# A change to a kernel

A Trainium2 kernel in raw Bass. Each change is traced through the code before it is run; then its result is given, and at the end why.

## The inputs

From the reference program:

~~~python
kernel_name = 'mk_flamingo_gated_d2_seqx_r2_a54e1a'
~~~

The reference program's inputs, by name, type and shape:

~~~text
x: float32 [8, 224, 512]
ctx_1024: float32 [8, 750, 512]
mask_BxSxS2_bf1: bool [8, 224, 750]
g_xattn: float32 [2]
g_ffn: float32 [2]
L0_xattn_Wq: float32 [512, 512]
L0_xattn_Wk: float32 [512, 512]
L0_xattn_Wv: float32 [512, 512]
L0_xattn_Wo: float32 [512, 512]
L0_ffn_w1: float32 [2048, 512]
L0_ffn_conv_w: float32 [2048, 1, 3]
L0_ffn_conv_b: float32 [2048]
L0_ffn_w2: float32 [512, 2048]
L1_xattn_Wq: float32 [512, 512]
L1_xattn_Wkv: float32 [512, 1024]
L1_xattn_Wo: float32 [512, 512]
L1_ffn_w_gate: float32 [1408, 512]
L1_ffn_w_up: float32 [1408, 512]
L1_ffn_w_down: float32 [512, 1408]
~~~

## The kernel

This version passes the check below. Parts that the changes do not touch are left out, as marked.

~~~python
from contextlib import ExitStack
import concourse.bass as bass
from concourse import mybir
F32 = mybir.dt.float32
BF16 = mybir.dt.bfloat16
I32 = mybir.dt.int32
U8 = mybir.dt.uint8
ALU = mybir.AluOpType
ACT = mybir.ActivationFunctionType
AX = mybir.AxisListType
P = 128
B, S, D, M = 8, 224, 512, 750
HALF = S // 2
KC = D // P
# ... lines 15 to 17 left out
EPS = 1e-5
MASKED = 2.0 ** 100
SPLIT_TERMS = ((0, 0), (0, 1), (1, 0))
class Chain:
    def __init__(self, eng, sem):
        self.eng, self.sem, self.base, self.k = eng, sem, 0, 0
    def link(self, ins):
        ins.then_inc(self.sem, 1)
        self.k += 1
        self.eng.wait_ge(self.sem, self.base + self.k)
    def enter_loop(self, i, per_turn):
        self.before = self.base + self.k
        self.per_turn = per_turn
        self.base, self.k = i * per_turn + self.before, 0
    def leave_loop(self, turns):
        assert self.k == self.per_turn, ("links in a turn", self.k)
        self.base, self.k = self.before + turns * self.per_turn, 0
def inverse_root(link, v, y, t):
    nc_v = link.nc.vector
    link(nc_v.tensor_scalar(v, v, EPS, None, ALU.add))
    link(nc_v.tensor_scalar(t.bitcast(I32), v.bitcast(I32), 1, None, ALU.logical_shift_right))
    link(nc_v.tensor_scalar(y.bitcast(I32), t.bitcast(I32), -1.0, float(0x5F3759DF), ALU.mult, ALU.add))
    for _ in range(3):
        link(nc_v.scalar_tensor_tensor(t, y, -0.5, y, ALU.mult, ALU.mult))
        link(nc_v.tensor_tensor(t, t, v, ALU.mult))
        link(nc_v.scalar_tensor_tensor(y, t, 1.5, y, ALU.add, ALU.mult))
# ... lines 44 to 49 left out
    def __init__(self, index, parity, last=None):
        self.index, self.parity, self.number = index, parity, last
# ... lines 52 to 59 left out
def cross_attention(nc, tag, x_in, x_out, ctx_t, weights, gate, masks, H):
    DK = D // H
    HC = H // KC
    G = HC // 2
    GROUPS = H // G
    VW = 2 * DK + 1
    scale = float(DK) ** -0.5
    stacked = DK == 32
    H2 = H // 2
    def quarter_units(q, b):
        kq = b + 1 if q < 3 else b + 2
        cc = (q + 1) % KC
# ... lines 72 to 84 left out
        if (b + 1).exists():
            turn = ((0, 1, 2), (3,), (4, 5), ()) if stacked else ((0, 1), (2,), (3, 4, 5), ())
# ... lines 87 to 92 left out
        use = (2, 0) if len(units) <= 2 * HC else (2, 0, 1, 3)
# ... lines 94 to 103 left out
    def prologue_steps(b):
        steps = [("X", 0, b), ("X", 1, b)]
        for cc in range(KC):
            steps += [("K", (cc, 0), b), ("K", (cc, 1), b), ("Q", cc, b)]
        for h in range(H):
            steps += [("heads", h, b)]
            steps += [("V", j, b) for j in range(NJ) if j * H // NJ == h]
            if h in (H2, H2 + 1):
                steps += [("X", h - H2, b + 1)]
            if h == H2 + 1:
                steps += [("M", 0, b)]
        return steps + [("M", 1, b), ("K", (0, 0), b + 1), ("K", (0, 1), b + 1), ("Q", 0, b + 1)]
    with ExitStack() as ctx:
        def sb(name, shape, dt):
# ... lines 118 to 125 stand in the diff
        k_tmp = sb("k_tmp", [P, 2, 2, M], BF16)
        q_tmp = sb("q_tmp", [P, 2, 2, S], BF16)
        k_st = sb("k_st", [P, 2, 16 * M], BF16)
        q_st = sb("q_st", [P, 2, 16 * S], BF16)
        v_st = sb("v_st", [P, 2, NJ, H, VW], BF16)
        p32 = sb("p32", [P, 2, NJ * S], F32)
        p_hl = sb("p_hl", [P, 2, 2, NJ * S], BF16)
        xin = sb("xin", [HALF, 2, D], F32)
        xn = sb("xn", [HALF, 2, D], F32)
        xnT = sb("xnT", [P, 2, KC, S], BF16)
        stats = sb("stats", [HALF, 2, 6], F32)
        mv = sb("mv", [HALF, 2, 2], F32)
        root = sb("root", [HALF, 7, 2], F32)
        bearer = sb("bearer", [HALF, 2], F32)
# ... lines 140 to 162 left out
        def fresh_queries(bank, k):
            t = bank.rearrange("p (c s) -> p c s", c=KC)
            return t[:, :, 0 if k == 0 else 2 * P - S:P]
        def maxima_banks(b, h, s):
            return (sm, psum[:, 0:2, :], psum[:, 2:4, :])[(2 * h + s) % 3] if b.number == 0 else sm
        w_in = [sem(f"w_in{n}") for n in range(4)]
        g_in, ctx_in, x_in_s, xres_in = sem("g_in"), sem("ctx_in"), sem("x_in"), sem("xres_in")
# ... lines 170 to 175 stand in the diff
        ctx_hi, ctx_split = sem("ctx_hi"), sem("ctx_split")
        xn_ready = sem("xn_ready")
        unit_mm, unit_hi, unit_done = sem("unit_mm"), sem("unit_hi"), sem("unit_done")
        st_ready, exp_done, phi_done, plo_done, pv_done = (
            sem("st_ready"), sem("exp_done"), sem("phi_done"), sem("plo_done"), sem("pv_done"))
        moments, roots = sem("moments"), sem("roots")
        sm_ready, sm_done, o_done = sem("sm_ready"), sem("sm_done"), sem("o_done")
# ... lines 183 to 189 stand in the diff
        class Units:
            def __init__(self, per_row=UBODY):
                self.base, self.k, self.per_row, self.start = 0, 0, per_row, 0
            def next(self):
                self.k += 1
                return self.base + self.k
            def bank(self):
                return banks[:, (self.start + self.k) % 2, :]
            def enter_loop(self, i):
                self.before = self.base + self.k
                self.base, self.k, self.start = self.before + i * (2 * self.per_row), 0, self.before
            def leave_loop(self):
                assert self.k == 2 * self.per_row, (self.k, self.per_row)
                self.base, self.k = self.before + PAIRS * 2 * self.per_row, 0
# ... lines 204 to 227 left out
        if stacked:
# ... lines 229 to 233 left out
        block = ctx.enter_context(nc.Block())
        @block.sync
        def _(sp):
            def load_weights():
                for n in range(4):
                    stage = k_st[:, n // 2, :].bitcast(F32)[:, (n % 2) * KC * D:(n % 2 + 1) * KC * D]
                    sp.dma_start(stage.rearrange("p (c n) -> p c n", c=KC),
# ... lines 241 to 246 stand in the diff
                sp.sem_inc(sp_steps, 1)
            def load_ctx(b, kh):
                at = 0 if b.number == 0 else value(b.index)
                if not (b.number == 0 and kh == 0):
                    sp.wait_ge(ctx_split, value(b.index * 2 + kh))
                    settle()
                sp.dma_start(c32[:, :, :], ctx_t[bass.ds(at, 1), :, :, kh * MK:(kh + 1) * MK].rearrange(
                    "o p c m -> p (o c) m")).then_inc(ctx_in, 16)
            def load_x(b):
                if b.number == 0:
                    at = 0
                else:
                    at = value(b.index)
                    sp.wait_ge(xn_ready, at)
# ... lines 261 to 276 left out
            def load_residual(b):
                at, sent = value(b.index), value(b.index * 32 + 1)
                sp.wait_ge(out_sent, sent)
                settle()
                sp.dma_start(xo[:, :, :], x_in[bass.ds(at, 1), :, :, :].rearrange(
                    "o s p d -> p (o s) d")).then_inc(xres_in, 16)
            def store(b, s, n_done):
                at, n_done = value(b.index), value(n_done)
                sp.wait_ge(unit_done, n_done)
# ... lines 286 to 302 stand in the diff
                    c0 = (0 if stacked else 8) + g * H2
                    dst = q_st[m_row + part:m_row + part + 1, b.parity, c0 * S:(c0 + H2) * S]
                    sp.dma_start(dst.rearrange("o (h s) -> o h s", h=H2),
                                 m_parts[:, g, part, :]).then_inc(m_in[g], 16)
            def after_unit(unit):
# ... lines 308 to 316 stand in the diff
                    store(b, k, n)
            def prologue(b):
                load_x(b + 1)
                load_ctx(b + 1, 0)
                for step in prologue_steps(b):
# ... lines 322 to 325 left out
                    if step == ("M", 1, b):
# ... lines 327 to 341 left out
            row = Item(0, 0, 0)
            load_x(row)
            load_ctx(row, 0)
            load_weights()
            load_ctx(row, 1)
            load_masks(row)
            sp.wait_ge(w_hi, 4)
# ... lines 349 to 356 stand in the diff
        def _(pool):
            chain = Chain(pool, pool_own)
            chain.link(nc.gpsimd.memset(ident[:, :], 0.0))
            nc.gpsimd.affine_select(out=ident[:, :], in_=ident[:, :], compare_op=ALU.not_equal, fill=1.0, base=0,
                                    pattern=[[-1, P]], channel_multiplier=1).then_inc(preset, 1)
            nc.gpsimd.memset(root[:, 4, :], EPS)
            nc.gpsimd.memset(root[:, 5, :], -0.5)
            chain.link(nc.gpsimd.memset(root[:, 6, :], 1.5))
            nc.gpsimd.memset(v_st[:, :, :, :, DK:DK + 1], 1.0).then_inc(preset, 1)
            def row_roots(b):
                v, y, t, half_v, eps, minus_half, three_halves = (root[:, k, :] for k in range(7))
                pool.wait_ge(moments, b.index + 1)
                if b.number != 0:
                    pool.wait_ge(xn_ready, b.index)
# ... lines 371 to 380 left out
                ins.then_inc(roots, 1)
# ... lines 382 to 393 left out
            def quarter(q, b):
                if b.exists():
                    for h in range(q * HC, (q + 1) * HC):
# ... lines 397 to 402 left out
                        nc.gpsimd.tensor_tensor(p_hl[0:MC, h % 2, 1, :], p32[0:MC, h % 2, :],
                                                p_hl[0:MC, h % 2, 0, :], ALU.subtract).then_inc(plo_done, 1)
            walk(pool.Fori, quarter, prologue, lambda i: chain.enter_loop(i, 2 * 9), lambda: chain.leave_loop(PAIRS))
        @block.scalar
        def _(act):
# ... lines 408 to 421 left out
            def mask_bias(b):
                if masks:
                    act.wait_ge(mask_in, (b.index + 1) * 16)
                    if b.number is None or b.number >= 2:
                        act.wait_ge(sm_done, (b.index - 1) * (2 * H))
                    nc.scalar.activation(mask_b[:, b.parity, :, :], mask8[:, :, :], ACT.Copy, scale=MASKED,
                                         bias=-MASKED).then_inc(mask_ready, 1)
            def mask_bias_t(b):
                if masks:
                    act.wait_ge(maskT_in, (b.index + 1) * 16)
                    if b.number is None or b.number >= 2:
                        act.wait_ge(st_ready, b.index * H)
                    nc.scalar.activation(maskT_b[:, b.parity, :, :], maskT8[:, :, :], ACT.Copy, scale=MASKED,
                                         bias=-MASKED).then_inc(mask_ready, 1)
            def unit_hi_part(unit):
                kind, k, b = unit
# ... lines 438 to 444 left out
                if kind == "K":
                    cc, kh = k
                    if b.number is None or b.number > 0 or cc >= 2:
                        moved = b.index + 1 if cc >= 2 else b.index
                        act.wait_ge(st_in[(cc - 2) % KC], moved * (N_ST_DMA * 16))
# ... lines 450 to 452 left out
                elif kind == "V":
                    if k == 0 and (b.number is None or b.number >= 2):
                        act.wait_ge(pv_done, (b.index - 1) * H)
# ... lines 456 to 467 left out
            def exponentials(b, h):
                hd = b.index * H + h
                par = h % 2
                act.wait_ge(st_ready, H + hd + 1)
# ... lines 472 to 521 left out
        def _(dve):
            own = Chain(dve, dve_own)
# ... lines 524 to 526 left out
            def split_weights():
                for n in range(4):
# ... lines 529 to 531 left out
                    nc.vector.tensor_tensor(hl[:, 1, :], stage, hl[:, 0, :], ALU.subtract).then_inc(w_lo, 1)
            def row_moments(b):
# ... lines 534 to 538 left out
                nc.vector.bn_aggr(mv[:, 1, :], stats[:, 1, :]).then_inc(moments, 1)
            def normalise(b):
                dve.wait_ge(roots, b.index + 1)
# ... lines 542 to 544 left out
                ins.then_inc(xn_ready, 1)
            def split_ctx(b, kh):
                cols = slice(kh * MK, (kh + 1) * MK)
                dve.wait_ge(ctx_hi, b.index * 2 + kh + 1)
                nc.vector.tensor_tensor(chl[:, 1, :, cols], c32[:, :, :], chl[:, 0, :, cols],
                                        ALU.subtract).then_inc(ctx_split, 1)
            def unit_lo_part(unit):
                kind, k, b = unit
# ... lines 553 to 556 left out
                if kind == "OP":
                    dve.wait_ge(unit_mm, n)
                    dve.wait_ge(xres_in, (b.index + 1) * 16)
                    nc.vector.scalar_tensor_tensor(xo[:, k, :], bank[0:HALF, :], tg[0:HALF, 0:1], xo[:, k, :],
                                                   ALU.mult, ALU.add).then_inc(unit_done, 1)
                    return
                dve.wait_ge(unit_hi, his.next())
                if kind == "K":
                    cc, kh = k
# ... lines 566 to 606 left out
            def outputs(b, g):
                dve.wait_ge(pv_done, b.index * H + (g + 1) * G)
# ... lines 609 to 613 left out
                nc.vector.tensor_tensor(dst, acc[:, :, :, 0:DK], o_rec[:, :, :].unsqueeze(3).broadcast_to(
                    [P, 2, G, DK]), ALU.mult).then_inc(o_done, 1)
# ... lines 616 to 633 left out
            def quarter(q, b):
# ... lines 635 to 637 left out
                for j in range(HC):
# ... lines 639 to 647 left out
                    if (h - 1) % G == 0:
                        row, done = (b, h - 2) if h >= 2 else (b + -1, H - 2 + h)
# ... lines 650 to 672 left out
        def _(pe):
            units = Units()
            pe.sem_inc(st_ready, H)
# ... lines 676 to 687 left out
            def unit_products(unit):
                kind, k, b = unit
# ... lines 690 to 694 left out
                if kind == "X" and k == 0:
                    pe.wait_ge(xn_ready, b.index + 1)
                if kind == "OT" and k == 0:
                    pe.wait_ge(o_done, (b.index + 1) * GROUPS)
                if kind == "M":
                    pe.wait_ge(sm_done, (b.index * H + (k + 1) * H2) * 2)
                if kind == "OP" and k == 0:
                    pe.wait_ge(unit_done, n - 1)
                elif not (isinstance(n, int) and n <= 2):
                    pe.wait_ge(unit_done, n - 2)
                if kind == "K":
                    cc, kh = k
# ... lines 707 to 728 left out
            def scores_t(b, h):
                hd = b.index * H + h
                if h % HC == 0:
                    pe.wait_ge(st_in[h // HC], (b.index + 1) * (N_ST_DMA * 16))
# ... lines 733 to 748 left out
            def scores(b, h, s):
                if h % HC == 0 and s == 0:
                    pe.wait_ge(st_in[h // HC], (b.index + 1) * (N_ST_DMA * 16))
# ... lines 752 to 764 left out
            def values(b, h):
# ... lines 766 to 768 left out
                if h % G == 0 and not (b.number == 0 and h == 0):
                    pe.wait_ge(o_done, b.index * GROUPS + h // G)
                for s in range(2):
                    c0 = (s * G + h % G) * VW
# ... lines 773 to 788 left out
            def quarter(q, b):
                slots = slots_of(q, b)
                for j in range(HC):
# ... lines 792 to 800 left out
                    if h < 2 and (b + -1).exists():
                        values(b + -1, H - 2 + h)
# ... lines 803 to 807 left out
                        scores(b + 1, h, 1)
                    for unit in slots[4 * j + 3]:
                        unit_products(unit)
# ... lines 811 to 819 stand in the diff
    NG = FC // GC
    RING = 4
    W = F * D // P
    with ExitStack() as ctx:
        def sb(name, shape, dt):
            return ctx.enter_context(nc.sbuf_tensor(f"{tag}_{name}", shape, dt))
        def pb(name, shape, dt=F32):
            return ctx.enter_context(nc.psum_tensor(f"{tag}_{name}", shape, dt))
        def sem(name):
            return ctx.enter_context(nc.semaphore(f"{tag}_{name}"))
        w32 = sb("w32", [P, 2, W], F32)
        w1q = sb("w1q", [P, KC, F], BF16)
# ... lines 832 to 843 left out
        xin = sb("xin", [HALF, 2, D], F32)
        xn = sb("xn", [HALF, 2, D], F32)
        xq = sb("xq", [HALF, 2, D], BF16)
        stats = sb("stats", [HALF, 2, 6], F32)
        mv = sb("mv", [HALF, 2, 2], F32)
        root = sb("root", [HALF, 3, 2], F32)
# ... lines 850 to 870 left out
        up = pb("up", [P, 2, 512])
# ... lines 872 to 876 left out
        w_in = [[sem(f"w_in{n}_{q}") for q in range(4)] for n in range(2)]
        small_in, x_in_s, xres_in, out_sent = sem("small_in"), sem("x_in"), sem("xres_in"), sem("out_sent")
# ... lines 879 to 881 left out
        xn_ready, xq_ready, xT_ready, xqT_ready, dB_mm, dB_ready = (
            sem("xn_ready"), sem("xq_ready"), sem("xT_ready"), sem("xqT_ready"), sem("dB_mm"), sem("dB_ready"))
# ... lines 884 to 888 left out
        h_scaled, hq_ready, down_ready, y_ready = sem("h_scaled"), sem("hq_ready"), sem("down_ready"), sem("y_ready")
        dve_own, pool_own = sem("dve_own"), sem("pool_own")
        QH = FC // 2
        def turns(engine_loop, turn, enter=None, leave=None):
            turn(0, 0)
            with engine_loop(0, (B - 2) // 2) as i:
                if enter:
                    enter(i)
                for n in range(2):
                    turn(i * 2 + (1 + n), 1 - n)
            if leave:
                leave()
            turn(B - 1, 1)
            turn(B, 0)
        def in_range(b):
            return not isinstance(b, int) or 0 <= b < B
        def quantise_weight(engine, own, n, wq, cols=slice(0, W)):
# ... lines 906 to 912 left out
        def _(sp):
            sp.dma_start(xin[:, :, :], x_in[0:1, :, :, :].rearrange("o s p d -> p (o s) d")).then_inc(x_in_s, 16)
            sp.dma_start(cw[:, :, :], conv_w).then_inc(small_in, 16)
            sp.dma_start(cb[:, :], conv_b).then_inc(small_in, 16)
            sp.dma_start(g_sb[:, :], gate.partition_broadcast(P)).then_inc(small_in, 16)
# ... lines 918 to 924 left out
            def turn(b, par):
                if in_range(b + 1):
                    sp.wait_ge(xn_ready, b + 1)
# ... lines 928 to 934 left out
                sp.dma_start(xres[:, :, :], x_in[bass.ds(b - 1, 1), :, :, :].rearrange(
                    "o s p d -> p (o s) d")).then_inc(xres_in, 16)
                for s in range(2):
                    sp.wait_ge(y_ready, (b - 1) * 2 + s + 2)
                    sp.sem_inc(sp_steps, 1)
                    sp.dma_start(x_out[bass.ds(b - 1, 1), s:s + 1, :, :].rearrange("o s p d -> p (o s d)"),
                                 xo[:, s, :]).then_inc(out_sent, 16)
            turns(sp.Fori, turn)
# ... lines 943 to 948 stand in the diff
            pool.wait_ge(preset, 2)
            nc.gpsimd.affine_select(out=ident[:, :], in_=ident[:, :], compare_op=ALU.not_equal, fill=1.0, base=0,
                                    pattern=[[-1, P]], channel_multiplier=1).then_inc(preset, 1)
# ... lines 952 to 959 left out
            def turn(b, par):
                if in_range(b - 1):
                    pool.wait_ge(sB_ready, b)
                    for q in range(2):
                        part = h[:, 1 - par, q * QH:(q + 1) * QH, :]
                        nc.gpsimd.tensor_tensor(part, part, sB[:, :].unsqueeze(1).broadcast_to([P, QH, S]),
                                                ALU.mult).then_inc(h_scaled, 1)
            turns(pool.Fori, turn)
        @block.scalar
        def _(act):
# ... lines 970 to 986 left out
            def turn(b, par):
                for g in range(NG if in_range(b) else 0):
# ... lines 989 to 992 left out
                    for c in range(GC):
                        ch = g * GC + c
                        src = conv[:, g % 2, c * S:(c + 1) * S]
# ... lines 996 to 1011 left out
        def _(dve):
            own = Chain(dve, dve_own)
# ... lines 1014 to 1024 left out
            def normalise(b):
# ... lines 1026 to 1028 left out
                ins.then_inc(xn_ready, 1)
                dve.wait_ge(xn_ready, b + 1)
                link(nc.vector.tensor_reduce(amax[:, :], xn[:, :, :], AX.X, ALU.max, apply_absolute_value=True))
                link(nc.vector.tensor_scalar(amax[:, :], amax[:, :], 1e-5, None, ALU.max))
            def quantise(b):
# ... lines 1034 to 1039 left out
                nc.vector.tensor_scalar(xq[:, :, :], xn[:, :, :], -ROUND, None, ALU.add).then_inc(xq_ready, 1)
# ... lines 1041 to 1049 left out
            for n in range(2):
# ... lines 1051 to 1055 left out
                nc.vector.tensor_reduce(w_sum[:, n:n + 1], part_sums[:, :], AX.X, ALU.add).then_inc(sums_ready, 1)
# ... lines 1057 to 1059 left out
                nc.vector.reciprocal(w_scale[:, n:n + 1], w_mean[:, n:n + 1]).then_inc(scale_ready, 1)
                if n == 0:
                    dve.wait_ge(scale_ready, 1)
                    quantise_weight(nc.vector, own, 0, w1q).then_inc(w_ready[0], 1)
# ... lines 1064 to 1068 left out
            def finish_group(b, par, g):
                dve.wait_ge(th_ready, b * NG + g + 1)
                nc.vector.scalar_tensor_tensor(h[:, par, g * GC:(g + 1) * GC, :], th[:, g % RING, :, :], 1.0,
                                               t[:, g % RING, :, :], ALU.add, ALU.mult).then_inc(h_ready, 1)
# ... lines 1073 to 1098 left out
            def round_hidden(b, par, q):
                dve.wait_ge(h_scaled, b * 2 + q + 1)
                part = slice(q * QH, (q + 1) * QH)
                nc.vector.tensor_scalar(hqT[:, part, :], h[:, par, part, :], ROUND, -ROUND, ALU.add,
                                        ALU.add).then_inc(hq_ready, 1)
            def add_residual(b):
                dve.wait_ge(xres_in, (b + 1) * 16)
                dve.wait_ge(out_sent, b * 32 + 1)
                for s in range(2):
                    dve.wait_ge(down_ready, b * 2 + s + 1)
                    nc.vector.scalar_tensor_tensor(xo[:, s, :], down[0:HALF, s, :], dq2[:, s:s + 1], xres[:, s, :],
                                                   ALU.mult, ALU.add).then_inc(y_ready, 1)
            def turn(b, par):
                if in_range(b):
                    dve.wait_ge(dB_ready, b + 1)
                for g in range(NG):
# ... lines 1115 to 1125 left out
                    if g == NG - 2 and isinstance(b, int) and b == 0:
                        quantise_weight(nc.vector, own, 1, w2q, slice(0, W // 2)).then_inc(w_ready[1], 1)
# ... lines 1128 to 1143 left out
        def _(pe):
# ... lines 1145 to 1150 left out
            def prepare(b):
                pe.wait_ge(xq_ready, b + 1)
# ... lines 1153 to 1188 left out
            def turn(b, par):
# ... lines 1190 to 1202 left out
                if in_range(b - 1):
                    pe.wait_ge(w_ready[1], 2)
                    for s in range(2):
                        for c in range(FC):
                            if s == 0 and c % QH == 0:
                                pe.wait_ge(hq_ready, (b - 1) * 2 + c // QH + 1)
# ... lines 1209 to 1218 left out
                    ins.then_inc(hmT_ready, 1)
            prepare(0)
            pe.wait_ge(w_ready[0], 1)
# ... lines 1222 to 1235 stand in the diff
    return a.rearrange("p (k j) -> p k j", j=16)
def fp4_rescale(engine, dst, t, scales):
    return engine.tensor_tensor(in_blocks(dst), in_blocks(t), scales.unsqueeze(2).broadcast_to(
        [t.shape[0], t.shape[1] // 16, 16]), ALU.mult)
def fp4_ffn(nc, tag, x_in, x_out, w_gate, w_up, w_down, gate):
    F = w_gate.shape[0]
    FC = F // P
    T = B * S // P
    GROUPS = [(0, 512), (512, 512), (1024, F - 1024)]
    TR = [(0, 4), (4, 4), (8, 3)]
    NG = len(GROUPS)
    x_in = x_in.rearrange("b s p d -> (b s p) d").rearrange("(t p) d -> t p d", p=P)
    x_out = x_out.rearrange("b s p d -> (b s p) d").rearrange("(t p) d -> t p d", p=P)
    with ExitStack() as ctx:
        def sb(name, shape, dt):
            return ctx.enter_context(nc.sbuf_tensor(f"{tag}_{name}", shape, dt))
        def pb(name, shape, dt=F32):
            return ctx.enter_context(nc.psum_tensor(f"{tag}_{name}", shape, dt))
        def sem(name):
            return ctx.enter_context(nc.semaphore(f"{tag}_{name}"))
        NW = KC * D
# ... lines 1257 to 1263 stand in the diff
        tg = sb("tg", [P, 1], F32)
        ident = sb("ident", [P, P], F32)
        xin = sb("xin", [P, D], F32)
# ... lines 1267 to 1283 stand in the diff
        gp = pb("gp", [P, NG, 512])
        up = pb("up", [P, NG, 512])
# ... lines 1286 to 1297 stand in the diff
        h_scaled, hq_ready = sem("h_scaled"), sem("hq_ready")
        down_ready, y_ready = sem("down_ready"), sem("y_ready")
        def piece(n):
            w, (f0, m) = (w_gate, w_up, w_down)[n // NG], TR[n % NG]
            if n < 2 * NG:
                return w[f0 * P:(f0 + m) * P, :].rearrange("(c p) n -> p c n", p=P), (m, D)
            return w[:, f0 * P:(f0 + m) * P].rearrange("(c p) n -> p c n", p=P), (KC, m * P)
        def adds_on_gpsimd(n):
            return n % 3 == 1
        def staged(n, buffers):
            c, cols = piece(n)[1]
            return buffers[:, n % buffers.shape[1], 0:c * cols]
        def weight_blocks(n):
            c, cols = piece(n)[1]
            view = staged(n, w32).rearrange("p (c n) -> p c n", c=c)
            f0, m = TR[n % NG]
            if n < 2 * NG:
                return [([view[:, f, k * P:(k + 1) * P] for f in range(m)],
                         lambda part, k=k: gu[:, n // NG, part, k, f0 * P:(f0 + m) * P]) for k in range(KC)]
            return [([view[:, k, f * P:(f + 1) * P] for k in range(KC)],
                     lambda part, f=f: wd[:, part, f0 + f, :]) for f in range(m)]
# ... lines 1319 to 1325 left out
        def turns(engine_loop, turn, enter=None, leave=None):
            turn(0, 0)
            with engine_loop(0, (T - 4) // 2) as i:
                if enter:
                    enter(i)
                for n in range(2):
                    turn(i * 2 + (1 + n), 1 - n)
            if leave:
                leave()
            for t in range(T - 3, T + 1):
                turn(t, t % 2)
        def number_known(t):
            return isinstance(t, int)
        def in_range(t):
            return not number_known(t) or 0 <= t < T
        block = ctx.enter_context(nc.Block())
        @block.sync
        def _(sp):
            for n in range(NP):
# ... lines 1345 to 1347 left out
                sp.dma_start(staged(n, w32).rearrange("p (c n) -> p c n", c=c), src).then_inc(w_in[n % 4], 16)
                if n == 0:
                    sp.dma_start(g_sb[:, :], gate.partition_broadcast(P)).then_inc(g_in, 16)
                    sp.dma_start(xin[:, :], x_in[0, :, :]).then_inc(x_in_s, 16)
            for t in (1, 2):
                sp.wait_ge(xn_ready, t)
                sp.dma_start(xin[:, :], x_in[t, :, :]).then_inc(x_in_s, 16)
            sp.sem_inc(out_sent, 1)
            def turn(t, par):
                if in_range(t + 3):
                    sp.wait_ge(xn_ready, t + 3)
# ... lines 1359 to 1361 left out
                if in_range(t - 1):
                    sp.wait_ge(out_sent, (t - 1) * 16 + 1)
                    sp.sem_inc(sp_steps, 1)
                    sp.dma_start(xo[:, :], x_in[bass.ds(t - 1, 1), :, :].rearrange(
# ... lines 1366 to 1368 left out
                    sp.dma_start(x_out[bass.ds(t - 1, 1), :, :].rearrange("o p d -> p (o d)"),
                                 xo[:, :]).then_inc(out_sent, 16)
            turns(sp.Fori, turn)
            sp.wait_ge(out_sent, T * 16 + 1)
        @block.gpsimd
        def _(pool):
            own = Chain(pool, pool_own)
            nc.gpsimd.memset(ident[:, :], 0.0).then_inc(preset, 1)
# ... lines 1377 to 1382 stand in the diff
                if adds_on_gpsimd(n):
# ... lines 1384 to 1412 stand in the diff
            nc.scalar.activation(tg[:, :], g_sb[:, :], ACT.Tanh).then_inc(gate_ready, 1)
            k = 0
            for n in range(NP):
                for src, dst in weight_blocks(n):
                    act.wait_ge(wt_mm, k + 1)
                    nc.scalar.activation(dst(0), w_banks[k % 4][:, 0:len(src) * P], ACT.Copy).then_inc(wt_hi, 1)
# ... lines 1419 to 1429 left out
            def h_hi(t, g):
                act.wait_ge(tb_mm, h_use(t + 1, g))
                f0, m = TR[g]
                nc.scalar.activation(hqT[:, 0, f0:f0 + m, :].rearrange("p c s -> p (c s)"), tb[:, 0:m * P],
                                     ACT.Copy).then_inc(tb_hi, 1)
            def turn(t, par):
# ... lines 1436 to 1446 left out
            turns(act.Fori, turn)
        @block.vector
        def _(dve):
            own = Chain(dve, dve_own)
            link = Linker(nc, own)
            def w_scale(n):
                dve.wait_ge(w_in[n % 4], (n // 4 + 1) * 16)
# ... lines 1454 to 1461 stand in the diff
                ins.then_inc(w_scaled, 1)
            def w_lo(n):
                k = blocks_before[n]
                for src, dst in weight_blocks(n):
                    dve.wait_ge(wt_hi, k + 1)
# ... lines 1467 to 1487 stand in the diff
                                        xqT[:, 0, :, :].rearrange("p c s -> p (c s)"),
                                        ALU.subtract).then_inc(tb_done, 1)
            def make_h(t, par, g):
                c0, w = GROUPS[g]
                dve.wait_ge(th_ready, t * NG + g + 1)
                dst = h[:, par, c0:c0 + w]
                nc.vector.scalar_tensor_tensor(dst, th[:, g, 0:w], 1.0, gp[:, g, 0:w], ALU.add,
# ... lines 1495 to 1506 stand in the diff
                nc.vector.tensor_tensor(hqT[:, 1, f0:f0 + m, :].rearrange("p c s -> p (c s)"), tb[:, 0:m * P],
                                        hqT[:, 0, f0:f0 + m, :].rearrange("p c s -> p (c s)"),
                                        ALU.subtract).then_inc(tb_done, 1)
# ... lines 1510 to 1522 stand in the diff
                        x_scale(t + 3)
                if in_range(t + 2):
                    x_lo(t + 2)
                if in_range(t - 1):
                    dve.wait_ge(xres_in, t * 16)
                    dve.wait_ge(down_ready, t)
                    nc.vector.scalar_tensor_tensor(xo[:, :], down[:, :], tg[:, 0:1], xo[:, :], ALU.mult,
                                                   ALU.add).then_inc(y_ready, 1)
            dve.sem_inc(y_ready, 1)
            for n in range(NP):
                w_scale(n)
# ... lines 1534 to 1545 stand in the diff
                make_h(0, 0, g)
            x_lo(1)
            turns(dve.Fori, turn, lambda i: own.enter_loop(i, 2 * FFN1_LINKS),
                  lambda: own.leave_loop((T - 4) // 2))
        @block.tensor
        def _(pe):
            pe.wait_ge(preset, 2)
            k = 0
            for n in range(NP):
                pe.wait_ge(w_quant, n + 1)
                for src, _ in weight_blocks(n):
# ... lines 1557 to 1563 left out
            def x_transpose(t):
                pe.wait_ge(xq_ready, t + 1)
# ... lines 1566 to 1570 left out
            def gate_up(t, g):
# ... lines 1572 to 1575 left out
                c0, w = GROUPS[g]
# ... lines 1577 to 1582 left out
            def h_transpose(t, par, g):
                if g == 0:
                    pe.wait_ge(hq_ready, t + 1)
                pe.wait_ge(tb_done, h_use(t + 1, g) - 1)
                f0, m = TR[g]
# ... lines 1588 to 1591 left out
            def turn(t, par):
# ... lines 1593 to 1605 left out
                                                   start=(c == 0 and j == 0), stop=(c == FC - 1 and j == 2))
                    ins.then_inc(down_ready, 1)
            x_transpose(0)
            for g in range(NG):
# ... lines 1610 to 1621 stand in the diff
def kernel(x, ctx_1024, mask_BxSxS2_bf1, g_xattn, g_ffn, L0_xattn_Wq, L0_xattn_Wk, L0_xattn_Wv, L0_xattn_Wo,
           L0_ffn_w1, L0_ffn_conv_w, L0_ffn_conv_b, L0_ffn_w2, L1_xattn_Wq, L1_xattn_Wkv, L1_xattn_Wo,
           L1_ffn_w_gate, L1_ffn_w_up, L1_ffn_w_down):
# ... lines 1625 to 1629 left out
    arrays = {
        "x": lay(np.asarray(x).reshape(B, 2, HALF, D)),
        "ctx_t": lay(np.asarray(ctx_1024).reshape(B, M, KC, P).transpose(0, 3, 2, 1)),
# ... lines 1633 to 1658 left out
~~~

## The check

Each version is built for the chip and then run in the instruction-level simulator with its race detector on. The run must end, and the outputs must be finite and agree with the reference within bounds. A version can fail by a data race, a semaphore race, a deadlock, NaN or inf, wrong values, a read of memory that it has not written, or a refusal by the build. The simulator fills memory that was never written with NaN and refuses most reads of bytes that still belong to an earlier tile. The race detector takes semaphore waits and drains, with what follows from them, as order. Queue order serves between TensorE's matmuls and transposes, except in the row-tile case below; on another engine it does not order a compute instruction's write after an earlier compute instruction's read, whatever the distance. It also counts as data races, when nothing orders them, two engines on one PSUM bank and 32-partition quadrant, reads included; two matmuls from different row tiles of one tiling mode into one bank and quadrant; and two Pool instructions in which different Q7 cores both read or both write the same 16 partitions, the cores being counted from each operand's start partition. A wait on an engine's compute instruction covers its earlier compute instructions. Most reads of SBUF or PSUM bytes last written under another tensor's name are refused, padding included.

## Change 1, to the kernel above

~~~diff
--- before.py
+++ after.py
@@ -118,8 +118,12 @@
             return ctx.enter_context(nc.sbuf_tensor(f"{tag}_{name}", shape, dt))
         def pb(name, shape):
             return ctx.enter_context(nc.psum_tensor(f"{tag}_{name}", shape, F32))
+        sems = []
         def sem(name):
-            return ctx.enter_context(nc.semaphore(f"{tag}_{name}"))
+            sems.append(nc.alloc_semaphore(f"{tag}_{name}"))
+            return sems[-1]
+        q_dram = nc.dram_tensor(f"{tag}_q", (KC, 2, P, S), BF16, kind="Internal").ap()
+        k_dram = nc.dram_tensor(f"{tag}_k", (KC, 2, P, M), BF16, kind="Internal").ap()
         w_sb = sb("w", [P, 4, 2, KC, D], BF16)
         c32 = sb("c32", [P, KC, MK], F32)
         chl = sb("chl", [P, 2, KC, M], BF16)
@@ -170,6 +174,7 @@
         st_in = [sem(f"st_in{c}") for c in range(KC)]
         m_in = [sem(f"m_in{g}") for g in range(2)]
         out_sent = sem("out_sent")
+        kq_sent = sem("kq_sent")
         sp_steps = sem("sp_steps")
         preset = sem("preset")
         w_hi, w_lo, gate_ready = sem("w_hi"), sem("w_lo"), sem("gate_ready")
@@ -183,7 +188,7 @@
         dve_own, pool_own = sem("dve_own"), sem("pool_own")
         if masks:
             mask_in, maskT_in, mask_ready = sem("mask_in"), sem("maskT_in"), sem("mask_ready")
-        N_ST_DMA = 6 * HC
+        N_ST_DMA = 6
         mid = Item(3, 1)
         UBODY = sum(len(quarter_units(q, b) + last_unit(q, b)) for q, b in ((2, mid), (3, mid), (0, mid + 1), (1, mid + 1)))
         PAIRS = (B - 2) // 2
@@ -241,6 +246,7 @@
                                  weights[n].rearrange("(c p) n -> p c n", p=P)).then_inc(w_in[n], 16)
             sp.dma_start(g_sb[:, :], gate.partition_broadcast(P)).then_inc(g_in, 16)
             units = Units()
+            n_sent = Units(KC)
             def value(v):
                 return v if isinstance(v, int) else sp.snap(v)
             def settle():
@@ -286,17 +292,25 @@
                 settle()
                 sp.dma_start(x_out[bass.ds(at, 1), s:s + 1, :, :].rearrange(
                     "o s p d -> p (o s d)"), xo[:, s, :]).then_inc(out_sent, 16)
-            def regroup(b, cc, n_done, stack, tmp, width, parts):
+            def send_k(cc, n_done):
                 sp.wait_ge(unit_done, n_done)
+                sp.dma_start(k_dram[cc].rearrange("a p m -> p a m"), k_tmp[:, cc % 2, :, :]).then_inc(kq_sent, 16)
+            def send_q_and_regroup(b, cc, n_done):
+                n_done, n_both = value(n_done), value(n_sent.next() * 32)
+                n_used = value((b.index - 1) * H + (cc + 1) * HC)
+                sp.wait_ge(unit_done, n_done)
+                sp.dma_start(q_dram[cc].rearrange("a p s -> p a s"), q_tmp[:, cc % 2, :, :]).then_inc(kq_sent, 16)
+                sp.wait_ge(kq_sent, n_both)
                 if b.number is None or b.number >= 2:
-                    n_used = value((b.index - 1) * H + (cc + 1) * HC)
                     settle()
                     sp.wait_ge(st_ready, n_used)
-                for (row, col), part in zip(((0, 0), (32, 0), (64, 0)) if stacked else ((0, 0), (64, 0), (0, 8)), parts):
-                    for h in range(HC):
-                        c0 = col + cc * HC + h
-                        sp.dma_start(stack[row:row + DK, b.parity, c0 * width:(c0 + 1) * width],
-                                     tmp[h * DK:(h + 1) * DK, cc % 2, part, :]).then_inc(st_in[cc], 16)
+                for stack, tmp, width, parts in ((k_st, k_dram, M, (0, 1, 0)), (q_st, q_dram, S, (0, 0, 1))):
+                    for (row, col), part in zip(((0, 0), (32, 0), (64, 0)) if stacked else ((0, 0), (64, 0), (0, 8)),
+                                                parts):
+                        c0 = col + cc * HC
+                        sp.dma_start(stack[row:row + DK, b.parity, c0 * width:(c0 + HC) * width].rearrange(
+                            "p (h n) -> p h n", h=HC), tmp[cc, part].rearrange(
+                            "(h p) n -> p h n", h=HC)).then_inc(st_in[cc], 16)
             def move_maxima(b, g, n_done):
                 sp.wait_ge(unit_done, n_done)
                 for part in range(3):
@@ -308,9 +322,9 @@
                 kind, k, b = unit
                 n = units.next()
                 if kind == "K" and k[1] == 1:
-                    regroup(b, k[0], value(n), k_st, k_tmp, M, (0, 1, 0))
+                    send_k(k[0], value(n))
                 elif kind == "Q":
-                    regroup(b, k, value(n), q_st, q_tmp, S, (0, 0, 1))
+                    send_q_and_regroup(b, k, n)
                 elif kind == "M":
                     move_maxima(b, k, n)
                 elif kind == "OP":
@@ -349,8 +363,10 @@
             sp.wait_ge(w_lo, 4)
             def enter(i):
                 units.enter_loop(i)
+                n_sent.enter_loop(i)
             def leave():
                 units.leave_loop()
+                n_sent.leave_loop()
             walk(sp.Fori, quarter, prologue, enter, leave)
             sp.wait_ge(out_sent, B * 2 * 16 + 1)
         @block.gpsimd
@@ -811,9 +827,10 @@
                 for unit in last_unit(q, b):
                     unit_products(unit)
             walk(pe.Fori, quarter, prologue, units.enter_loop, units.leave_loop)
+    return sems
 LINKS_PER_ROW = 44 - 14
 ROUND = 1.5 * 2.0 ** 23
-def bit_ffn(nc, tag, x_in, x_out, w1T, conv_w, conv_b, w2T, gate):
+def bit_ffn(nc, tag, x_in, x_out, w1T, conv_w, conv_b, w2T, gate, old_sems):
     F = w1T.shape[1]
     FC = F // P
     GC = 2
@@ -943,6 +960,7 @@
             sp.wait_ge(out_sent, B * 2 * 16 + 1)
         @block.gpsimd
         def _(pool):
+            nc.clear_and_free_semaphores(old_sems)
             nc.gpsimd.memset(ones[:, :], 1.0).then_inc(preset, 1)
             pool.wait_ge(preset, 1)
             nc.gpsimd.memset(ident[:, :], 0.0).then_inc(preset, 1)
@@ -1222,14 +1240,19 @@
             turns(pe.Fori, turn)
 FFN0_LINKS = 28
 STEP = 1.5 * 2.0 ** 22
-def fp4_scale(link, src, mags, scales, unscales, powers, t, floor):
+def fp4_scale(link, src, scales, small, powers, t, floor):
+    fp4_divide(link, src, scales, small, t, floor)
+    return fp4_powers(link, powers, t)
+def fp4_divide(link, src, scales, small, t, floor):
     nv = link.nc.vector
     blocks = [src.shape[0], src.shape[1] // 16, 16]
-    link(nv.tensor_reduce(mags, in_blocks(src), AX.X, ALU.max, apply_absolute_value=True))
-    link(nv.tensor_scalar(scales, mags, 1.0 / 6.0, floor, ALU.mult, ALU.max))
-    link(nv.reciprocal(unscales, scales))
-    link(nv.tensor_scalar(unscales, unscales, 1.0 - 2.0 ** -22, None, ALU.mult))
-    link(nv.tensor_tensor(in_blocks(t), in_blocks(src), unscales.unsqueeze(2).broadcast_to(blocks), ALU.mult))
+    link(nv.tensor_reduce(small, in_blocks(src), AX.X, ALU.max, apply_absolute_value=True))
+    link(nv.tensor_scalar(scales, small, 1.0 / 6.0, floor, ALU.mult, ALU.max))
+    link(nv.reciprocal(small, scales))
+    link(nv.tensor_scalar(small, small, 1.0 - 2.0 ** -22, None, ALU.mult))
+    link(nv.tensor_tensor(in_blocks(t), in_blocks(src), small.unsqueeze(2).broadcast_to(blocks), ALU.mult))
+def fp4_powers(link, powers, t):
+    nv = link.nc.vector
     link(nv.tensor_scalar(powers.bitcast(I32), t.bitcast(I32), 0x7F800000, None, ALU.bitwise_and))
     return nv.tensor_scalar(powers, powers, 1.0, STEP, ALU.max, ALU.mult)
 def in_blocks(a):
@@ -1257,7 +1280,7 @@
         w32 = sb("w32", [P, 4, NW], F32)
         wt = sb("wt", [P, 2, NW], F32)
         wp = sb("wp", [P, 2, NW], F32)
-        w_small = sb("w_small", [P, 2, 3, NW // 16], F32)
+        w_scales = sb("w_scales", [P, 2, NW // 16], F32)
         gu = sb("gu", [P, 2, 2, KC, F], BF16)
         wd = sb("wd", [P, 2, FC, D], BF16)
         g_sb = sb("g", [P, 1], F32)
@@ -1267,17 +1290,18 @@
         xn = sb("xn", [P, D], F32)
         xt = sb("xt", [P, D], F32)
         xp = sb("xp", [P, D], F32)
-        x_small = sb("x_small", [P, 3, D // 16], F32)
+        x_scales = sb("x_scales", [P, D // 16], F32)
         xq = sb("xq", [P, D], F32)
+        bearer = sb("bearer", [P, 1], F32)
         stats = sb("stats", [P, 6], F32)
         mv = sb("mv", [P, 2], F32)
-        root = sb("root", [P, 3, 1], F32)
+        root = sb("root", [P, 7], F32)
         xqT = sb("xqT", [P, 2, KC, P], BF16)
         th = sb("th", [P, NG, 512], F32)
         h = sb("h", [P, 2, F], F32)
         ht = sb("ht", [P, F], F32)
         hp = sb("hp", [P, F], F32)
-        h_small = sb("h_small", [P, 3, F // 16], F32)
+        h_scales = sb("h_scales", [P, F // 16], F32)
         hq = sb("hq", [P, 2, F], F32)
         hqT = sb("hqT", [P, 2, FC, P], BF16)
         xo = sb("xo", [P, D], F32)
@@ -1286,12 +1310,15 @@
         tb = pb("tb", [P, 512])
         down = pb("down", [P, 512])
         w_banks = [tb[:, :], gp[:, 0, :], gp[:, 1, :], gp[:, 2, :]]
+        spare = up[:, NG - 1, GROUPS[NG - 1][1]:512]
+        h_small, x_small = spare[:, 0:F // 16], spare[:, F // 16:F // 16 + D // 16]
         w_in = [sem(f"w_in{n}") for n in range(4)]
         w_scaled, w_quant, wt_mm, wt_hi, wt_done = (
             sem("w_scaled"), sem("w_quant"), sem("wt_mm"), sem("wt_hi"), sem("wt_done"))
         g_in, x_in_s, xres_in, out_sent = sem("g_in"), sem("x_in"), sem("xres_in"), sem("out_sent")
         sp_steps, preset, gate_ready = sem("sp_steps"), sem("preset"), sem("gate_ready")
         dve_own, pool_own = sem("dve_own"), sem("pool_own")
+        moments, roots = sem("moments"), sem("roots")
         xn_ready, x_scaled, xq_ready = sem("xn_ready"), sem("x_scaled"), sem("xq_ready")
         tb_mm, tb_hi, tb_done = sem("tb_mm"), sem("tb_hi"), sem("tb_done")
         gu_ready, th_ready, gated, h_made = sem("gu_ready"), sem("th_ready"), sem("gated"), sem("h_made")
@@ -1377,6 +1404,9 @@
             pool.wait_ge(preset, 1)
             nc.gpsimd.affine_select(out=ident[:, :], in_=ident[:, :], compare_op=ALU.not_equal, fill=1.0, base=0,
                                     pattern=[[-1, P]], channel_multiplier=1).then_inc(preset, 1)
+            nc.gpsimd.memset(root[:, 4:5], EPS)
+            nc.gpsimd.memset(root[:, 5:6], -0.5)
+            own.link(nc.gpsimd.memset(root[:, 6:7], 1.5))
             for n in range(NP):
                 pool.wait_ge(w_scaled, n + 1)
                 t, p = staged(n, wt), staged(n, wp)
@@ -1384,29 +1414,48 @@
                     own.link(nc.gpsimd.tensor_tensor(t, t, p, ALU.add))
                 own.link(nc.gpsimd.tensor_tensor(t, t, p, ALU.subtract))
                 fp4_rescale(nc.gpsimd, staged(n, w32), t,
-                            w_small[:, n % 2, 1, 0:t.shape[1] // 16]).then_inc(w_quant, 1)
+                            w_scales[:, n % 2, 0:t.shape[1] // 16]).then_inc(w_quant, 1)
+            def x_root(t):
+                v, y, r, half_v, eps, minus_half, three_halves = (root[:, k:k + 1] for k in range(7))
+                pool.wait_ge(moments, t + 1)
+                if not (number_known(t) and t == 0):
+                    pool.wait_ge(xn_ready, t)
+                own.link(nc.gpsimd.tensor_tensor(v, mv[:, 1:2], eps, ALU.add))
+                nc.gpsimd.tensor_tensor(y, v, minus_half, ALU.pow)
+                own.link(nc.gpsimd.tensor_tensor(half_v, v, minus_half, ALU.mult))
+                for n in range(2):
+                    own.link(nc.gpsimd.tensor_tensor(r, y, y, ALU.mult))
+                    own.link(nc.gpsimd.tensor_tensor(r, r, half_v, ALU.mult))
+                    own.link(nc.gpsimd.tensor_tensor(r, r, three_halves, ALU.add))
+                    ins = nc.gpsimd.tensor_tensor(y, y, r, ALU.mult)
+                    if n == 0:
+                        own.link(ins)
+                ins.then_inc(roots, 1)
             def x_round(t):
                 pool.wait_ge(x_scaled, t + 1)
                 own.link(nc.gpsimd.tensor_tensor(xt[:, :], xt[:, :], xp[:, :], ALU.add))
                 own.link(nc.gpsimd.tensor_tensor(xt[:, :], xt[:, :], xp[:, :], ALU.subtract))
                 if not (number_known(t) and t == 0):
                     pool.wait_ge(tb_mm, x_use(t - 3))
-                fp4_rescale(nc.gpsimd, xq[:, :], xt[:, :], x_small[:, 1, :]).then_inc(xq_ready, 1)
+                fp4_rescale(nc.gpsimd, xq[:, :], xt[:, :], x_scales[:, :]).then_inc(xq_ready, 1)
             def h_round(t, par):
                 pool.wait_ge(h_scaled, t + 1)
                 own.link(nc.gpsimd.tensor_tensor(ht[:, :], ht[:, :], hp[:, :], ALU.add))
                 own.link(nc.gpsimd.tensor_tensor(ht[:, :], ht[:, :], hp[:, :], ALU.subtract))
                 if not (number_known(t) and t <= 1):
                     pool.wait_ge(tb_mm, h_use(t - 1, NG - 1))
-                fp4_rescale(nc.gpsimd, hq[:, par, :], ht[:, :], h_small[:, 1, :]).then_inc(hq_ready, 1)
+                fp4_rescale(nc.gpsimd, hq[:, par, :], ht[:, :], h_scales[:, :]).then_inc(hq_ready, 1)
             def turn(t, par):
+                if in_range(t + 3):
+                    x_root(t + 3)
                 if in_range(t):
                     h_round(t, par)
                 if in_range(t + 3):
                     x_round(t + 3)
             for t in range(3):
+                x_root(t)
                 x_round(t)
-            turns(pool.Fori, turn, lambda i: own.enter_loop(i, 2 * 4), lambda: own.leave_loop((T - 4) // 2))
+            turns(pool.Fori, turn, lambda i: own.enter_loop(i, 2 * (4 + 9)), lambda: own.leave_loop((T - 4) // 2))
         @block.scalar
         def _(act):
             act.wait_ge(g_in, 16)
@@ -1454,8 +1503,8 @@
                 if n >= 2:
                     dve.wait_ge(w_quant, n - 1)
                 src, t, p = staged(n, w32), staged(n, wt), staged(n, wp)
-                m, s, u = (w_small[:, n % 2, k, 0:src.shape[1] // 16] for k in range(3))
-                ins = fp4_scale(link, src, m, s, u, p, t, 1e-12)
+                blocks = src.shape[1] // 16
+                ins = fp4_scale(link, src, w_scales[:, n % 2, 0:blocks], up[:, n % 2, 0:blocks], p, t, 1e-12)
                 if not adds_on_gpsimd(n):
                     link(ins)
                     ins = nc.vector.tensor_tensor(t, t, p, ALU.add)
@@ -1467,21 +1516,20 @@
                     nc.vector.tensor_tensor(dst(1), w_banks[k % 4][:, 0:len(src) * P], dst(0),
                                             ALU.subtract).then_inc(wt_done, 1)
                     k += 1
-            def x_normalise(t):
+            def x_moments(t):
                 dve.wait_ge(x_in_s, (t + 1) * 16)
                 link(nc.vector.bn_stats(stats[:, :], xin[:, :]))
-                nc.vector.memset(root[:, 2, :], 0.0)
-                link(nc.vector.bn_aggr(mv[:, :], stats[:, :]))
-                link(nc.vector.tensor_copy(root[:, 0, :], mv[:, 1:2]))
-                inverse_root(link, root[:, 0, :], root[:, 1, :], root[:, 2, :])
-                nc.vector.tensor_scalar(xn[:, :], xin[:, :], mv[:, 0:1], root[:, 1, :], ALU.subtract,
+                nc.vector.memset(bearer[:, :], 0.0)
+                nc.vector.bn_aggr(mv[:, :], stats[:, :]).then_inc(moments, 1)
+            def x_normalise(t):
+                dve.wait_ge(roots, t + 1)
+                nc.vector.tensor_scalar(xn[:, :], xin[:, :], mv[:, 0:1], root[:, 1:2], ALU.subtract,
                                         ALU.mult).then_inc(xn_ready, 1)
             def x_scale(t):
                 dve.wait_ge(xn_ready, t + 1)
                 if not (number_known(t) and t == 0):
                     dve.wait_ge(xq_ready, t)
-                fp4_scale(link, xn[:, :], x_small[:, 0, :], x_small[:, 1, :], x_small[:, 2, :], xp[:, :], xt[:, :],
-                          1e-12).then_inc(x_scaled, 1)
+                fp4_scale(link, xn[:, :], x_scales[:, :], x_small, xp[:, :], xt[:, :], 1e-12).then_inc(x_scaled, 1)
             def x_lo(t):
                 dve.wait_ge(tb_hi, x_use(t - 2))
                 nc.vector.tensor_tensor(xqT[:, 1, :, :].rearrange("p c s -> p (c s)"), tb[:, :],
@@ -1495,12 +1543,13 @@
                                                ALU.mult).then_inc(gated, 1)
                 dve.wait_ge(gated, t * NG + g + 1)
                 nc.vector.tensor_tensor(dst, dst, up[:, g, 0:w], ALU.mult).then_inc(h_made, 1)
-            def h_scale(t, par):
+            def h_divide(t, par):
                 dve.wait_ge(h_made, (t + 1) * NG)
                 if not (number_known(t) and t == 0):
                     dve.wait_ge(hq_ready, t)
-                fp4_scale(link, h[:, par, :], h_small[:, 0, :], h_small[:, 1, :], h_small[:, 2, :], hp[:, :],
-                          ht[:, :], 2e-12).then_inc(h_scaled, 1)
+                fp4_divide(link, h[:, par, :], h_scales[:, :], h_small, ht[:, :], 2e-12)
+            def h_powers():
+                fp4_powers(link, hp[:, :], ht[:, :]).then_inc(h_scaled, 1)
             def h_lo(t, g):
                 f0, m = TR[g]
                 dve.wait_ge(tb_hi, h_use(t + 1, g))
@@ -1510,13 +1559,17 @@
             def turn(t, par):
                 if in_range(t - 1):
                     h_lo(t - 1, 0)
+                if in_range(t + 3):
+                    x_moments(t + 3)
                 if in_range(t):
-                    h_scale(t, par)
+                    h_divide(t, par)
                 for g in range(NG):
+                    if g < NG - 1 and in_range(t - 1):
+                        h_lo(t - 1, g + 1)
+                    if g == 0 and in_range(t):
+                        h_powers()
                     if in_range(t + 1):
                         make_h(t + 1, 1 - par, g)
-                    if g < NG - 1 and in_range(t - 1):
-                        h_lo(t - 1, g + 1)
                     if g == 0 and in_range(t + 3):
                         x_normalise(t + 3)
                     if g == 1 and in_range(t + 3):
@@ -1534,12 +1587,14 @@
                 if n >= 2:
                     w_lo(n - 2)
             for t in range(2):
+                x_moments(t)
                 x_normalise(t)
                 x_scale(t)
                 w_lo(NP - 2 + t)
             dve.wait_ge(gate_ready, 1)
             link(nc.vector.tensor_scalar(tg[:, :], tg[:, :], 0.5, None, ALU.mult))
             x_lo(0)
+            x_moments(2)
             x_normalise(2)
             x_scale(2)
             for g in range(NG):
@@ -1610,12 +1665,12 @@
                 gate_up(0, g)
             x_transpose(1)
             turns(pe.Fori, turn)
-FFN1_LINKS = 27
+FFN1_LINKS = 13
 def program(nc, x, ctx_t, mask, mask_t, g_xattn, g_ffn, Wq0T, Wk0T, Wv0T, Wo0T, w1T, conv_w, conv_b, w2T,
             Wq1, Wkv1, Wo1, w_gate, w_up, w_down, out):
     x1, x2, x3 = (nc.dram_tensor(f"x{n}", (B, 2, HALF, D), F32, kind="Internal").ap() for n in (1, 2, 3))
-    cross_attention(nc, "a0", x, x1, ctx_t, (Wq0T, Wk0T, Wv0T, Wo0T), g_xattn[0:1], None, 16)
-    bit_ffn(nc, "f0", x1, x2, w1T, conv_w, conv_b, w2T, g_ffn[0:1])
+    a0_sems = cross_attention(nc, "a0", x, x1, ctx_t, (Wq0T, Wk0T, Wv0T, Wo0T), g_xattn[0:1], None, 16)
+    bit_ffn(nc, "f0", x1, x2, w1T, conv_w, conv_b, w2T, g_ffn[0:1], a0_sems)
     cross_attention(nc, "a1", x2, x3, ctx_t, (Wq1, Wkv1[:, 0:D], Wkv1[:, D:2 * D], Wo1), g_xattn[1:2],
                     (mask, mask_t), 8)
     fp4_ffn(nc, "f1", x3, out, w_gate, w_up, w_down, g_ffn[1:2])
~~~

### Trace

1. The hunks, in order.
 - cross_attention: semaphores come from `nc.alloc_semaphore` and are collected in `sems`. New DRAM scratch `q_dram` (KC,2,P,S) and `k_dram` (KC,2,P,M). New `kq_sent`. `N_ST_DMA` goes from 6*HC to 6.
 - SP: `n_sent = Units(KC)`. `regroup` becomes `send_k` and `send_q_and_regroup`, which go through DRAM. Loop enter and leave are extended. `return sems`.
 - bit_ffn: takes `old_sems`, and Pool clears and frees them.
 - fp4 helpers: scale is split into divide and powers. One `small` buffer replaces mags and unscales.
 - fp4 buffers: `w_scales`, `x_scales`, `h_scales`, `bearer`, and `root` [P,7]. `h_small` and `x_small` lie in `up[:, 2, ...]`. New semaphores `moments` and `roots`.
 - Pool: root constants, `x_root`, and 2*(4+9) links per pair of turns.
 - DVE: `w_scale` scratch in `up[:, n % 2]`, `x_moments`, `h_divide`/`h_powers`, `h_lo` moved ahead of `make_h`, new prologue calls, `FFN1_LINKS` 27 to 13.

2. `st_in` count. `send_q_and_regroup` runs two stacks with three parts each, so 6 DMAs on `st_in[cc]`. That equals `N_ST_DMA = 6`, with each consumer scaling by `N_ST_DMA * 16`. Closed.

3. `kq_sent` count. For each cc the order is K then Q, and each sends one DMA of 16. At the first Q the wait is 1*32 with exactly two DMAs sent; at the second it is 64 with four. The next K is issued only after this wait, so no later increment can fill the count. `n_sent.enter_loop` adds i*2*KC = 8i, and `leave_loop` expects k == 8, which is four Q units in each of two rows. Closed.

4. Can `k_dram[cc]` or `q_dram[cc]` be rewritten while the regroup reads it? ACT waits at a K unit: `moved = b.index + 1 if cc >= 2 else b.index` and `act.wait_ge(st_in[(cc - 2) % KC], moved * (N_ST_DMA * 16))`. K(cc+2) of row b, or K(cc-2) of row b+1, therefore waits for row b's `st_in[cc]`. This precedes K(cc) of row b+1, whose `unit_done` SP awaits before sending. The same wait protects `k_tmp[cc % 2]`, since regroup follows the full `kq_sent`. Closed on the printed lines.

5. Shapes. The destination is [DK, HC, width]. The source `tmp[cc, part]` is (P, width), read as `(h p) n -> p h n` with P = HC*DK. They match, and the SBUF partition is dim 0. Closed.

6. `nc.clear_and_free_semaphores(old_sems)` is the first Pool line of the f0 block. Could an a0 wait still be pending? It runs in the block after a0's, and SP's a0 stream ends with `sp.wait_ge(out_sent, B * 2 * 16 + 1)`. Whether the builder places a barrier at the end of a block is not shown, so nothing is concluded against it.

7. Link counts in fp4. On DVE one turn has: `x_moments` 1, `h_divide` 5, `fp4_powers` for h 1, `x_scale` 5+1. The total is 13 = `FFN1_LINKS`. On Pool, `x_root` links v, half_v, four in the first pass and three in the second, 9 in all. With four rounding links this is 13 = 4+9. Closed.

8. `x_root` data. `y` is written without a link, but the following linked `half_v` covers it. `mv` is rewritten by `bn_aggr` only after the linked `bn_stats`, whose wait covers the earlier `x_normalise` read. `root[:, 1:2]` is overwritten after `pool.wait_ge(xn_ready, t)`. `roots` carries one increment per t, and DVE waits t+1. Closed.

9. Fit of the spare columns. TR covers 4+4+3 chunks, so F = 1408 and group 2 is 384 wide. Spare is columns 384:512, 128 wide. `h_small` needs 88 and `x_small` 32, total 120. It fits. fp32 writes by VectorE into PSUM are legal, and each instruction has at most one PSUM input (`in_blocks(src)` with `small`). Closed for legality and overlap in bytes.

10. `w_scale` scratch in `up` banks 0 and 1. The weight transposes of PE use `w_banks`, which are `tb` and `gp`. `gate_up(0, g)` comes after the weight loop and x_transpose(0). Its stationary or moving data need `x_lo(0)`, which DVE issues after all `w_scale` calls. No conflict is seen here.

11. Bank sharing by `x_small`. It lies in `up[:, 2, 472:504]`, the same 2 KiB bank as the group 2 output `up[:, 2, 0:384]`, on all 128 partitions. The Trainium skill's PSUM page says disjoint columns do not help: a TensorE write and a VectorE access must be kept apart by bank and quadrant. Is `x_scale` ordered against `gate_up(., 2)`?

12. The prologue by hand. DVE runs:
 - `x_lo(0)`, whose `tb_done` makes `xqT` complete;
 - `x_moments(2)`, `x_normalise(2)`, `x_scale(2)`;
 - then `make_h(0, 0, g)` for g = 0, 1, 2.
 PE runs `x_transpose(0)`, then `for g in range(NG): gate_up(0, g)`, then `x_transpose(1)`.
 With `x_lo(0)` done, both inputs of `gate_up(0, 2)` exist. Meanwhile `x_scale(2)` executes `tensor_reduce(small, ...)`, reads it for `scales`, writes `reciprocal(small, scales)`, and reads it again for `t`.

13. Does a DVE wait put `x_scale(2)` after `gate_up(0, 2)`? Ahead of it stand `x_in_s` 48 (SP's DMA) and `roots` 3 (Pool); its own waits, beside its links, are `xn_ready` 3 and `xq_ready` 2 (Pool). The Pool chain for these waits on `moments`, `x_scaled` and `tb_mm, x_use(t - 3)` for earlier transposes. For `x_round(1)` that is x_transpose(0), which PE issues before the `gate_up(0, g)` loop. The first DVE wait that depends on `gate_up(0, 2)` is `th_ready` 3 in `make_h(0, 0, 2)`, issued after `x_scale(2)`.

14. Does a PE wait put `gate_up(0, 2)` after `x_scale(2)`? The wait lines inside `gate_up` are left out. For t = 0 there is no earlier `h_made` to need, and its data dependence is on `x_lo(0)`. The `x_scaled` 3 increment reaches PE through `xq_ready` 3, which belongs to x_transpose(2), later in the stream. Making gate_up(0, 2) wait for that would have had no purpose before the change, when x_small was in SBUF; the diff adds no line to PE. The two accesses are unordered.

15. A middle trip, t = 5. DVE: `h_divide(5)` in bank 2, `h_lo(4, 1)`, `h_powers`, `make_h(6, 0)`, `h_lo(4, 2)`, `make_h(6, 1)`, `x_scale(8)` in bank 2, `make_h(6, 2)`. Of other engines' work, `make_h(6, 1)` waits only for group 1's tanh. Bank 2's next matmuls are `gate_up(6, 2)`, which must precede the `make_h(6, 2)` standing after `x_scale(8)`. Whether `h_lo(4, 2)` covers them depends on the left-out PE order, so the same hazard is only likely here. The prologue finding does not need it.

16. Deadlock. `x_moments(t+3)` precedes `h_divide(t)` and feeds Pool's `x_root(t+3)`, which Pool runs first in its turn. Its wait for `xn_ready` t+3 was met in the previous DVE turn. No cycle is found.

17. Weighing. DRAM regrouping, counts and the root on Pool close. The forecast is a data race on PSUM bank `up[:, 2]` between `x_scale(2)` on VectorE and `gate_up(0, 2)` on TensorE, first met in the fp4 prologue. The data bytes are disjoint, so values would not show it, but the detector counts the bank. The remaining doubt is the unseen waits of `gate_up`.

Verdict before the run: it fails with a data race (chance of passing: 7 in 100).

### Result

The version failed with a data race.

~~~text
PsumBankConflict: PSUM bank conflict (core 0): PE WRITE(f1_up) and the earlier DVE READ(f1_up) both use PSUM bank 5, partitions 0-31, and nothing orders them: the earlier instruction is DVE instruction #2455 and engine PE is only synchronized with DVE instructions through #2446.
Prior Instruction I-16611 : DVE TensorTensor wait:S[f1_dve_own]>=80 out=[dt.float32@f1_xt_set:[[512, 128], [1, 512]]] in=[dt.float32@f1_xn_set:[[512, 128], [1, 512]], dt.float32@f1_up_set+1496:[[1536, 128], [1, 32], [0, 16]]] op=AluOpType.mult  update:S[f1_dve_own]++1
Current Instruction I-17270 :  PE Matmult out=[dt.float32@f1_up_set+1024:[[1536, 128], [1, 384]]] in=[dt.bfloat16@f1_gu_set+12288:[[22528, 128], [1, 384]], dt.bfloat16@f1_xqT_set:[[1024, 128], [1, 128]]] start_tensor_calc=True stop_tensor_calc=False tile_size=(128, 128) tile_position=(0, 0) 
~~~

## Trying a fix

Steps 12 to 14 found it: DVE #2455 reads `x_small` (`f1_up`+1496, column 472) while `gate_up(0, 2)` writes `f1_up`+1024, both bank 5; PE's wait reaches only #2446. Here the scratch can leave that shared bank; SBUF cures `h_small` and `x_small` without adding waits.

~~~diff
--- before.py
+++ after.py
@@ -1311,6 +1311,6 @@
         down = pb("down", [P, 512])
         w_banks = [tb[:, :], gp[:, 0, :], gp[:, 1, :], gp[:, 2, :]]
-        spare = up[:, NG - 1, GROUPS[NG - 1][1]:512]
-        h_small, x_small = spare[:, 0:F // 16], spare[:, F // 16:F // 16 + D // 16]
+        h_small = sb("h_small", [P, F // 16], F32)[:, :]
+        x_small = sb("x_small", [P, D // 16], F32)[:, :]
         w_in = [sem(f"w_in{n}") for n in range(4)]
         w_scaled, w_quant, wt_mm, wt_hi, wt_done = (
~~~

No scale scratch shares a bank with `gate_up` any more, and both buffers are used by DVE alone behind its links. They add 352 and 128 bytes per partition, while the single-buffer form already saved 3008, so SBUF should fit. The `w_scale` scratch in `up` banks 0 and 1 precedes `x_lo(0)`, hence `gate_up`. Link counts stay. The doubt is a later fault in the left-out turn order, hidden by this early stop. Chance of passing: 88 in 100.

The patched version passed the check.

The run confirms the cause; it was not run on a chip. The patch cures the fault and adds no wait, but gives up moving these two scratches to PSUM. "No scale scratch shares a bank with `gate_up` any more" is false: `w_scale` still uses `up` banks 0 and 1. That it comes before `gate_up` rests on the left-out waits of `gate_up`; the check that passed found no conflict there. "The single-buffer form already saved 3008" counts the PSUM move too; 2528 of it remains. No further place needs mending.

## Why change 1 failed

The deciding rule stands in the Trainium skill's PSUM page and in the check: two engines on one bank and quadrant need an order, whichever columns they touch. Before the change `x_small` and `h_small` lay in SBUF, so these lines needed none against the matmuls. A chip would be harmed when the accesses overlap in time: the page measures a `PSUM_COLLISION` error, status 1004, and mostly wrong data for the colliding reader, here the block reciprocals that feed `xt`.

The trace in hindsight. Steps 11 to 14 decided it. Step 14 rested on the left-out waits of `gate_up`; the result settles that doubt.

Step 17 is false for a chip: "values would not show it"; the PSUM page measures wrong reads even at disjoint columns.

Step 15's steady-state hazard rested on left-out PE order and is not shown by the failing run; the patched version lacks it, both scratches being in SBUF. Step 6's open point, the semaphore clear, is unchanged in the patched version, which passed.

To carry over. When scratch moves into the unused columns of a PSUM bank that matmuls write, check every scratch read and write for an order against those matmuls by bank and quadrant, the prologue included; disjoint columns do not separate them.
